# A change to a kernel

A Trainium2 kernel in raw Bass. Each change is traced through the code before it is run; then its result is given, and at the end why.

## The inputs

From the reference program:

~~~python
kernel_name = 'mk_adj_preln_d1_adj_r2_2ffb13'
_drawn_inputs = setup_inputs
def setup_inputs(seed: int=0):
    np.random.seed(seed)
    _w = jnp.asarray
    def _rec_inputs():
        import jax
        import jax.numpy as jnp
        _gk = jax.random.key(seed)
        x = -0.0001538 + 1 * jax.random.normal(jax.random.fold_in(_gk, 1), (64, 128, 384), jnp.float32)
        _a = jax.random.bernoulli(jax.random.fold_in(_gk, 2), 0.125, (64, 128, 128))
        _af = _a.astype(jnp.float32)
        _af = _af * jax.random.uniform(jax.random.fold_in(_gk, 3), (64, 128, 128), jnp.float32, 0.05, 0.999992)
        adj = _af
        return (x, adj)
    x, adj = _rec_inputs()
    def _L0_gnn_setup():
        import jax, jax.numpy as jnp
        import numpy as np
        B, N, D, H = (8, 512, 384, 12)
        HD = D // H
        def _split_heads(x):
            b, n, _ = x.shape
            return x.reshape(b, n, H, HD).transpose(0, 2, 1, 3)
        key = jax.random.key(seed)
        ks = jax.random.split(key, 10)
        input_graph = jax.random.normal(ks[0], (B, N, D), dtype=jnp.float32)
        u = jax.random.uniform(ks[1], (B, N, N), dtype=jnp.float32)
        keep = jax.random.uniform(ks[2], (B, N, N)) < 0.15
        adj = jnp.where(keep, u, 0.0)
        s = 1.0 / np.sqrt(D)
        Wq = jax.random.normal(ks[3], (D, D), dtype=jnp.float32) * s
        bq = jnp.zeros((D,), dtype=jnp.float32)
        Wk = jax.random.normal(ks[4], (D, D), dtype=jnp.float32) * s
        bk = jnp.zeros((D,), dtype=jnp.float32)
        Wv = jax.random.normal(ks[5], (D, D), dtype=jnp.float32) * s
        bv = jnp.zeros((D,), dtype=jnp.float32)
        beta = jnp.asarray(0.1, dtype=jnp.float32)
        return {'input_graph': input_graph, 'adj': adj, 'Wq': Wq, 'bq': bq, 'Wk': Wk, 'bk': bk, 'Wv': Wv, 'bv': bv, 'beta': beta}
    _L0_gnn_all = _L0_gnn_setup()
    _L0_gnn_in = {k: v for k, v in _L0_gnn_all.items() if k in ('Wq', 'bq', 'Wk', 'bk', 'Wv', 'bv', 'beta')}
    del _L0_gnn_all
    return {'x': x, 'adj': adj, 'L0_gnn_Wq': _L0_gnn_in['Wq'], 'L0_gnn_bq': _L0_gnn_in['bq'], 'L0_gnn_Wk': _L0_gnn_in['Wk'], 'L0_gnn_bk': _L0_gnn_in['bk'], 'L0_gnn_Wv': _L0_gnn_in['Wv'], 'L0_gnn_bv': _L0_gnn_in['bv'], 'L0_gnn_beta': _L0_gnn_in['beta']}
def setup_inputs(seed=0):
    import zlib
    import numpy as np
    out = dict(_drawn_inputs(seed))
    spreads = {'L0_gnn_bq': (0.0, 0.8), 'L0_gnn_bk': (0.0, 0.8), 'L0_gnn_bv': (0.0, 0.1)}
    factors = {}
    for name, (base, spread) in spreads.items():
        noise = np.random.default_rng([zlib.crc32(name.encode()), seed]).standard_normal(out[name].shape)
        drawn = base * np.exp(spread * noise) if base else spread * noise
        out[name] = jnp.asarray(drawn.astype(out[name].dtype))
    for name, factor in factors.items():
        out[name] = (out[name] * factor).astype(out[name].dtype)
    return out
~~~

## The kernel

This version passes the check below. Parts that the changes do not touch are left out, as marked.

~~~python
from contextlib import ExitStack
import concourse.bass as bass
from concourse import mybir
F32 = mybir.dt.float32
F32R = mybir.dt.float32r
ALU = mybir.AluOpType
ACT = mybir.ActivationFunctionType
HEADS = 12
GROUP = 4
EPS = 1e-5
MASKED = -9.0e15
LARGEST = 3.4028234663852886e38
TURN = -1.0
MASK_ORDER = [1, 0, 2, 3]
RING = 8
# ... lines 16 to 25 left out
def gnn_attention(nc, x, adj, wq, bq, wk, bk, wv, bv, beta, out):
    B, N, D = x.shape
    HD = D // HEADS
    P = 128
    KC = D // P
    HC = P // HD
    NG = B // GROUP
    SCALE = float(HD) ** -0.5
    assert N == P and D % P == 0 and P % HD == 0 and KC == 3 and HC == 4 and NG == 16
# ... lines 35 to 41 stand in the diff
        def sb(name, shape, dt=F32):
            return ctx.enter_context(nc.sbuf_tensor(name, shape, dt))
        def pb(name, shape):
            return ctx.enter_context(nc.psum_tensor(name, shape, F32))
        def sem(name):
            return ctx.enter_context(nc.semaphore(name))
        w_raw = sb("w_raw", [P, KC, 3 * D])
        w_hi = sb("w_hi", [P, KC, 3 * D], F32R)
        w_lo = sb("w_lo", [P, KC, 3 * D], F32R)
        ident = sb("ident", [P, P])
# ... lines 52 to 54 left out
        bv_rows = sb("bv_rows", [P, D])
# ... lines 56 to 59 left out
        x_ring = sb("x_ring", [P, RING * GROUP * D])
# ... lines 61 to 66 left out
        RUN = 2 * KC * HD
# ... lines 68 to 77 left out
        probs = sb("probs", [P, 2, HC, KC, N])
# ... lines 79 to 86 left out
        probsT = sb("probsT", [P, KC, HC * N])
# ... lines 88 to 95 left out
        PT_ps = pb("PT_ps", [P, 2, 512])
        G_ps = pb("G_ps", [P, 2, 512])
# ... lines 98 to 100 left out
        w_loaded = [sem(f"w_loaded{c}") for c in range(3)]
        bq_loaded, const_loaded = sem("bq_loaded"), sem("const_loaded")
        ident_zeroed, ident_ready = sem("ident_zeroed"), sem("ident_ready")
        consts_set = sem("consts_set")
        w_first = sem("w_first")
        w_hi_ready, w_lo_dve, w_lo_pool = sem("w_hi_ready"), sem("w_lo_dve"), sem("w_lo_pool")
        bq_ready, beta_ready = sem("bq_ready"), sem("beta_ready")
        x_first = [sem(f"x_first{i}") for i in range(GROUP + 3)]
        x_loaded = [sem(f"x_loaded{i}") for i in range(2 * GROUP)]
        adj_loaded = [sem(f"adj_loaded{i}") for i in range(2)]
        bn6_ready, stats_ready, eps_added, rstd_ready = sem("bn6_ready"), sem("stats_ready"), sem("eps_added"), sem("rstd_ready")
        xhat_ready, xhat_by_scalar, shift_ready = sem("xhat_ready"), sem("xhat_by_scalar"), sem("shift_ready")
        hT_in_psum = sem("hT_in_psum")
        rows_written = [sem(f"rows_written{i}") for i in range(2)]
        blocks_moved, hT_ready = [sem(f"blocks_moved{i}") for i in range(2)], sem("hT_ready")
        h_hi_stored, h_lo_stored = sem("h_hi_stored"), sem("h_lo_stored")
        qk_in_psum = sem("qk_in_psum")
        qk_stored = sem("qk_stored")
        mask_ready, bias_ready = sem("mask_ready"), sem("bias_ready")
        v_in_psum, v_stored = sem("v_in_psum"), sem("v_stored")
        scores_in_psum, mask_begun = sem("scores_in_psum"), sem("mask_begun")
        masked_one, masked, masked_four = sem("masked_one"), sem("masked"), sem("masked_four")
        probs_ready = [sem(f"probs_ready{m}") for m in range(KC)]
        probs_rows_written, probs_blocks_moved = sem("probs_rows_written"), [sem(f"probs_blocks_moved{i}") for i in range(2)]
        pT_in_psum = [sem(f"pT_in_psum{m}") for m in range(KC)]
# ... lines 126 to 135 stand in the diff
                self.i, self.off, self.s = i, off, s
                self.static = isinstance(i, int)
                n = 2 * i + off if self.static else FIRST_LOOP
                self.X = n < X_GROUPS
                self.M = X_GROUPS <= n <= NG - 2
                self.T = self.X or self.M
                self.P = 0 <= n <= NG - 1
                self.A = 1 <= n <= NG
                self.E = 0 <= 4 * (n - 1) + s - 1 < B
                self.O = 0 <= 4 * (n - 1) + s - 2 < B
                self.F = self.static and n >= NG
                self.L = self.O and not self.E
# ... lines 148 to 157 stand in the diff
                self.t = self.count(1)
                self.a = self.count(-1)
                self.e = self.a - 1
                self.o = self.a - 2
                if self.static and not self.T:
                    self.t = B
                self.norms, self.act_norms, self.stats = [self.count(2)], ([], [], []), [self.count(2) + 1]
                self.masks, self.parts = [self.count(0)], [s]
                if self.static:
                    if n == -1:
                        self.norms, self.stats = [], [GROUP] if s == GROUP - 1 else []
                    elif n == 0:
# ... lines 170 to 173 left out
                    elif n == 1 and s == 0:
                        self.norms, self.stats, self.masks = [], [12, 13], [3]
                        self.act_norms = [10, 11], [], []
                    elif n == 1 and s == 1:
# ... lines 178 to 192 left out
            def ring(self, d, s):
                half, low = (self.off + d) // 2, (self.off + d) % 2
                return ((self.i + half) % (RING // 2)) * (2 * GROUP * D) + (low * GROUP + s) * D
# ... lines 196 to 199 left out
            def place(self, q):
                if self.static:
                    return q % (2 * GROUP), q % (RING * GROUP) * D
# ... lines 203 to 205 left out
                return (self.par * GROUP + s) % (2 * GROUP), self.ring(2, s) if s < GROUP else self.ring(3, 0)
        def outT_last(m):
            return S_ps[:, m, 0:N]
        def pT_bank(z, m):
# ... lines 210 to 215 stand in the diff
            return isinstance(q, int) and GROUP <= q < 3 * GROUP
        def wait_xhat(eng, q):
            if by_scalar(q):
                eng.wait_ge(xhat_by_scalar, q - GROUP + 1)
            elif isinstance(q, int) and q < GROUP:
# ... lines 221 to 223 left out
        def started(count):
            return not isinstance(count, int) or count > 0
# ... lines 226 to 228 left out
        def hT_bank(z, s):
            return PT_ps[:, s % 2, 0:D] if z.P else S_ps[:, s, 0:D]
        def hT_of(z, s):
            return hT[:, s % 2, :] if z.M else hT_bank(z, s)
        def all_slots(body):
            for n in range(-1, NG + 1):
# ... lines 235 to 253 left out
        def _(sp):
            def load_first(q):
                sp.dma_start(x_ring[:, q * D:(q + 1) * D], x[q, :, :]).then_inc(x_first[q], 16)
            def load_weights(c, w, first, last, landed):
                sp.dma_start(w_raw[:, :, c * D + first:c * D + last], w.rearrange("(k p) n -> p k n", p=P)[:, :, first:last]).then_inc(landed, 16)
# ... lines 259 to 263 left out
            with nc.allow_non_contiguous_dma(reason="bias columns, once"):
                sp.dma_start(bq_raw[:, :], bq.rearrange("(m p) -> p m", p=P)).then_inc(bq_loaded, 16)
            load_first(GROUP + 1)
            load_weights(1, wk, 0, D, w_loaded[1])
            with nc.allow_non_contiguous_dma(reason="bias columns, once"):
                sp.dma_start(bk_col[:, :], bk.rearrange("(m p) -> p m", p=P)).then_inc(const_loaded, 16)
            sp.dma_start(x_ring[:, (GROUP + 2) * D:2 * GROUP * D].rearrange("p (s d) -> p s d", s=GROUP - 2), x_v[:, 1, 2:, :]).then_inc(x_first[GROUP + 2], 16)
            sp.dma_start(bv_rows[:, :], bv.rearrange("(a n) -> a n", a=1).broadcast_to([P, D])).then_inc(const_loaded, 16)
            sp.dma_start(beta_col[:, :], beta.rearrange("(a n) -> a n", a=1).broadcast_to([P, 1])).then_inc(const_loaded, 16)
            load_weights(2, wv, 0, D, w_loaded[2])
            def write_rows(pair):
                sp.dma_start(xhat_rows[pair, :, :], xhat_blocks[:, pair * HC * RUN:(pair + 1) * HC * RUN]).then_inc(rows_written[pair], 16)
            def read_blocks(pair, first, last):
                at = pair * HC * RUN
                for c in range(first, last):
                    came = xhat_rows[pair, :, c * RUN:(c + 1) * RUN].rearrange("(r p) n -> p r n", r=HC)
                    goes = xhat_moved[c * HD:(c + 1) * HD, at:at + HC * RUN].rearrange("p (r n) -> p r n", r=HC)
                    sp.dma_start(goes, came).then_inc(blocks_moved[pair], 16)
            def load_ahead(z):
                if z.T and z.s == 1:
                    if started(z.groups(0)):
                        sp.wait_ge(bias_ready, z.count(0) - 1)
                    sp.dma_start(adj_in[(z.par + 1) % 2][:, :, :],
                                 adj_v[:, bass.ds(z.groups(1), 1), :, :].rearrange("q g s k -> q (g s) k")).then_inc(adj_loaded[(z.par + 1) % 2], 16)
                if not (z.static and z.groups(3) >= NG):
                    if z.s == 0 and not (z.static and z.groups(0) <= 0):
                        sp.wait_ge(stats_ready, z.count(2))
                    for q in LOADS[z.s]:
                        sp.dma_start(x_ring[:, bass.ds(z.ring(3, q), D)],
                                     x_v[:, bass.ds(z.groups(3), 1), q, :].rearrange("t g d -> t (g d)")).then_inc(x_loaded[(z.par + 1) % 2 * GROUP + q], 16)
            def read_probs(z):
                sp.wait_ge(probs_rows_written, 16 * (z.e + 1))
                for c in range(HC):
                    came = probs_rows[(z.s - 1) % 2, :, c * FOUR:(c + 1) * FOUR].rearrange("(r p) n -> p r n", r=HC)
                    goes = probs_moved[c * HD:(c + 1) * HD, (z.s - 1) % 2, :].rearrange("p (r n) -> p r n", r=HC)
                    sp.dma_start(goes, came).then_inc(probs_blocks_moved[(z.s - 1) % 2], 16)
            def read_out(z, first, last):
                half = z.s // 2
                if first == 0:
                    sp.wait_ge(out_rows_written, 16 * z.pairs_written())
                for b in range(first, last):
                    came = out_rows[half, :, b * SIX:(b + 1) * SIX].rearrange("(j p) n -> p j n", j=HC)
                    goes = out_moved[b * HD:(b + 1) * HD, half, :].rearrange("p (j n) -> p j n", j=HC)
                    sp.dma_start(goes, came).then_inc(out_blocks_moved[half], 16)
            def write_probs(z):
                sp.wait_ge(probs_ready[0], z.a + 1)
                sp.dma_start(probs_rows[z.s % 2, :, :], probs_blocks[:, :]).then_inc(probs_rows_written, 16)
            def slot(z):
                first = z.static and z.groups(0) == 0
                begin = z.static and z.groups(0) == 1
                if first:
                    load_ahead(z)
                if begin:
                    if z.s == 0:
                        write_probs(z)
                        read_blocks(0, 0, HC)
# ... lines 320 to 326 stand in the diff
                if z.M and z.s == 0:
                    wait_xhat(sp, z.count(1) + GROUP - 1)
                    write_rows(1)
                if out_here:
                    read_out(z, 0, 1)
                if xhat_here and z.s == GROUP - 1:
                    sp.wait_ge(rows_written[0], 16 * z.groups(1))
                    if not first:
                        read_blocks(0, 0, 2)
                if z.M and z.s == 1:
                    sp.wait_ge(rows_written[1], 16 * z.groups(0))
                    read_blocks(1, 0, 2)
                if z.R and not begin:
                    read_probs(z)
                if out_here:
# ... lines 342 to 346 left out
                if z.W and z.s % 2 == 1:
                    half = 1 - z.s // 2
                    sp.wait_ge(outT_stored, z.o + 1)
                    sp.dma_start(out_rows[half, :, :], out_blocks[half]).then_inc(out_rows_written, 16)
# ... lines 351 to 357 stand in the diff
                    load_ahead(z)
                if z.L:
                    for m in range(KC):
                        sp.wait_ge(third_ready, m + 1)
                        sp.dma_start(out[z.o, :, m * P:(m + 1) * P], y[:, GROUP - 1, m * P:(m + 1) * P]).then_inc(out_written[GROUP - 1], 16)
            slots(sp, slot)
            for place in range(GROUP):
                sp.wait_ge(out_written[place], 16 * (NG if place < GROUP - 1 else NG + KC - 1))
        @block.gpsimd
        def _(pool):
            nc.gpsimd.memset(minus_half[:, :], -0.5).then_inc(consts_set, 1)
            nc.gpsimd.memset(eps_col[:, :], EPS).then_inc(consts_set, 1)
            nc.gpsimd.memset(ident[:, :], 0.0).then_inc(ident_zeroed, 1)
            pool.wait_ge(ident_zeroed, 1)
            nc.gpsimd.affine_select(out=ident[:, :], in_=ident[:, :], compare_op=ALU.not_equal, fill=1.0, base=0,
                                    pattern=[[-1, P]], channel_multiplier=1).then_inc(ident_ready, 1)
            pool.wait_ge(consts_set, 2)
            def deviation(q, s):
                pool.wait_ge(stats_ready, q + 1)
                nc.gpsimd.tensor_tensor(var_eps[:, s:s + 1], meanvar[:, s, 1:2], eps_col[:, :], ALU.add).then_inc(eps_added, 1)
# ... lines 378 to 390 left out
            def quotient(z, d):
                pool.wait_ge(rinv_ready, z.o + 1 - d)
                back = z.s - 2 - d
                place, half = back % GROUP, back // 2 % 2
                pool.wait_ge(out_blocks_moved[half], 16 * HC * (z.written(d) + 1))
                came = out_moved[:, half, :].rearrange("p (j s n) -> p s j n", j=HC, s=2)[:, z.s % 2 ^ d % 2, :, :].rearrange("p j (m d) -> p j m d", m=KC)
                if started(z.written(d)):
                    pool.wait_ge(out_written[place], 16 * z.written(d))
                nc.gpsimd.tensor_tensor(y[:, place, :].rearrange("p (j m d) -> p j m d", j=HC, m=KC), came,
                                        rinv[:, place, :].rearrange("p (j m) -> p j m", m=KC).unsqueeze(3).broadcast_to([P, HC, KC, HD]),
                                        ALU.mult).then_inc(moved_normalised, 1)
            def slot(z):
                if z.static and z.T and not z.P and z.s == 0:
# ... lines 404 to 408 left out
                for d in z.moved + z.turned:
                    back = z.s - 2 - d
                    at = z.ring(back // GROUP - 1, back % GROUP)
                    if d in z.moved:
                        quotient(z, d)
                        pool.wait_ge(moved_normalised, z.o + 1 - d)
# ... lines 415 to 421 stand in the diff
                        weights_low(KC + z.s)
            slots(pool, slot)
        @block.scalar
        def _(act):
            split = iter(SPLIT_ORDER)
            def weights_high():
                part = next(split)
                act.wait_ge(w_loaded[part // KC] if part else w_first, 16)
# ... lines 430 to 437 stand in the diff
                    act.wait_ge(masked, z.e + 1)
                    if started(z.e - 1):
                        act.wait_ge(rinv_ready, z.e - 1)
                for j in range(HC):
# ... lines 442 to 448 stand in the diff
                else:
                    act.wait_ge(masked, z.a + 1)
                if started(z.a - 1):
                    act.wait_ge(rinv_ready, z.a - 1)
# ... lines 453 to 456 left out
                for j in range(HC):
                    last = nc.scalar.activation(blocks[:, j, :, :], probs[:, a, j, 0, :].rearrange("p (c e) -> p c e", c=HC), ACT.Exp,
                                                bias=negmax[:, a, j * KC:j * KC + 1], scale=TURN, accum_out=rowsum[:, a, j:j + 1])
                last.then_inc(probs_ready[0], 1)
            def store_probsT(z, m):
                act.wait_ge(pT_in_psum[m], transposed(z, m))
# ... lines 463 to 468 stand in the diff
                    act.wait_ge(scores_in_psum, z.count(-1) - z.s)
                if u < KC:
                    nc.scalar.activation(qk[z.par][:, u, :], G_ps[:, u % 2, :], ACT.Identity, bias=bq_scaled[:, u:u + 1],
                                         scale=TURN * SCALE).then_inc(qk_stored, 1)
                else:
                    nc.scalar.activation(qk[z.par][:, u, :], G_ps[:, u % 2, :], ACT.Identity,
                                         bias=bk_col[:, u - KC:u - KC + 1]).then_inc(qk_stored, 1)
            def normalise(z, q):
                s, at = z.place(q)
                act.wait_ge(shift_ready, q - GROUP + 1)
                if q < 2 * GROUP:
                    act.wait_ge(hT_in_psum, q - 3)
                    goes, came = xhat[:, s % GROUP, :], x_ring[:, at:at + D]
                else:
                    goes, came = blocks_of(xhat_blocks, s % GROUP), x_ring[:, at:at + D].rearrange("p (k c e) -> p c k e", k=KC, c=HC)
                nc.scalar.activation(goes, came, ACT.Identity, bias=shift[:, s:s + 1], scale=rstd[:, s:s + 1]).then_inc(xhat_by_scalar, 1)
            def high_part(z, s):
# ... lines 486 to 489 left out
                if z.A:
                    act.wait_ge(v_in_psum, z.a - z.s + (s + 1))
                nc.scalar.activation(h_hi[(z.par + 1) % 2][:, :, s * N:(s + 1) * N],
                                     hT_of(z, s).rearrange("p (k t) -> p k t", k=KC), ACT.Relu).then_inc(h_hi_stored, 1)
            def slot(z):
                if z.L:
                    act.wait_ge(third_pv, KC)
                    nc.scalar.copy(outT[:, (KC - 1) * N:], outT_last(KC - 1)).then_inc(third_outT[KC - 1], 1)
                for q in z.act_norms[0]:
                    normalise(z, q)
                if z.T and not z.P:
                    high_part(z, z.s)
# ... lines 502 to 517 stand in the diff
                for q in z.act_norms[1]:
                    normalise(z, q)
                if z.Q:
                    exponentials_ahead(z)
                if z.X and z.P and z.between:
                    high_part(z, z.s)
# ... lines 524 to 535 stand in the diff
                if z.X and z.P and not z.between:
                    high_part(z, z.s)
                for q in z.act_norms[2]:
                    normalise(z, q)
                if z.static and z.T and not z.P and z.s == 1:
                    weights_high()
                if z.static and z.T and not z.P and z.s == GROUP - 1:
# ... lines 543 to 546 left out
                if z.static and z.P and z.groups(0) == 0 and z.s < GROUP - 1:
# ... lines 548 to 553 left out
        def _(dve):
# ... lines 555 to 558 left out
            def moments(q, at, s):
                nc.vector.bn_stats(bn6[:, s, :], x_ring[:, bass.ds(at, D)]).then_inc(bn6_ready, 1)
# ... lines 561 to 563 left out
            def normalise(z, q):
                s, at = z.place(q)
# ... lines 566 to 583 left out
            def mask_terms(q):
                par, place = q // GROUP % 2, q % GROUP
# ... lines 586 to 589 left out
                nc.vector.tensor_scalar(mask_term[:, :], adj_in[par][:, place, :], 0.0, TURN * MASKED, ALU.is_le, ALU.mult).then_inc(mask_ready, 1)
            def mask_bias(q):
                par, place = q // GROUP % 2, q % GROUP
# ... lines 593 to 597 left out
                nc.vector.scalar_tensor_tensor(out=bias[par][:, place, :], in0=adj_in[par][:, place, :], scalar=beta_turned[:, 0:1],
                                               in1=mask_term[:, :], op0=ALU.mult, op1=ALU.add).then_inc(bias_ready, 1)
            def store_outT(z):
                dve.wait_ge(pv_done, z.o + 1)
                if z.W:
                    if z.s % 2 == 0 and started(z.pairs_written() - 1):
                        dve.wait_ge(out_rows_written, 16 * (z.pairs_written() - 1))
                    nc.vector.transpose(out_blocks[1 - z.s // 2].rearrange("p (b s m d) -> p s m b d", b=HC, s=2, m=KC)[:, z.s % 2, :, :, :],
                                        outT_ps.rearrange("p (m b e) -> p m b e", m=KC, b=HC)).then_inc(outT_stored, 1)
                    return
                if z.o > FIRST_F:
# ... lines 609 to 620 stand in the diff
                dve.wait_ge(bias_ready, z.a + 1)
                if started(z.a - 1):
                    dve.wait_ge(pT_in_psum[2], z.a - 1)
                dve.wait_ge(scores_in_psum, z.a + 1).then_inc(mask_begun, 1)
                def one(j, m):
                    return nc.vector.tensor_tensor_reduce(probs[:, a, j, m, :], S_ps[:, j, m * N:(m + 1) * N], bias[(z.par + 1) % 2][:, z.s, :],
                                                          1.0, LARGEST, ALU.add, ALU.min, negmax[:, a, j * KC + m:j * KC + m + 1])
                if z.first_a:
                    for j in MASK_ORDER:
                        last = one(j, 0)
                    last.then_inc(masked_four, 1)
                for j, signal in zip(MASK_ORDER, (masked_one, None, None, masked)):
                    for m in range(1 if z.first_a else 0, KC):
                        last = one(j, m)
                    if signal is not None:
                        last.then_inc(signal, 1)
            def quotient(z):
                dve.wait_ge(rinv_ready, z.o + 1)
                dve.wait_ge(out_in_psum, z.o - FIRST_F + 1)
                place = (z.s - 2) % GROUP
                if started(z.written(0)):
                    dve.wait_ge(out_written[place], 16 * z.written(0))
                nc.vector.tensor_tensor(y[:, place, :].rearrange("p (h d) -> p h d", d=HD), out_ps.rearrange("p (h d) -> p h d", d=HD),
                                        rinv[:, place, :].unsqueeze(2).broadcast_to([P, HEADS, HD]), ALU.mult).then_inc(normalised, 1)
            def add_bv(z):
                dve.wait_ge(v_in_psum, z.a + 1)
                if started(z.a - 1):
                    dve.wait_ge(pv_done, z.a - 1)
                nc.vector.tensor_tensor(v[:, z.s % 2, :], v_ps, bv_rows[:, :], ALU.add).then_inc(v_stored, 1)
            def store_probsT(z, m):
                dve.wait_ge(pT_in_psum[m], transposed(z, m))
                dve.wait_ge(pv_done, z.e)
                nc.vector.tensor_copy(probsT[:, m, :], pT_bank(z, m)).then_inc(pT_stored[m], 1)
            def transpose_probs(z):
                dve.wait_ge(probs_blocks_moved[(z.s - 1) % 2], 64 * (z.moved_before() + 1))
                if started(z.e):
                    dve.wait_ge(pv_done, z.e)
                nc.vector.transpose(probsT[:, 0, :].rearrange("p (j r e) -> p r j e", j=HC, r=HC),
                                    probs_moved[:, (z.s - 1) % 2, :].rearrange("p (r j e) -> p r j e", r=HC, j=HC)).then_inc(pT_stored[0], 1)
            def last_output(z):
                reciprocals(z)
                dve.wait_ge(out_in_psum, z.o - FIRST_F)
                for m in range(KC - 1):
                    dve.wait_ge(third_pv, m + 1)
                    nc.vector.tensor_copy(outT[:, m * N:(m + 1) * N], outT_last(m)).then_inc(third_outT[m], 1)
                dve.wait_ge(out_written[GROUP - 1], 16 * z.written(0))
                dve.wait_ge(rinv_ready, z.o + 1)
                x_last = x_ring[:, z.place(z.o)[1]:z.place(z.o)[1] + D]
                for m in range(KC):
                    cols, hs = slice(m * P, (m + 1) * P), slice(m * HC, (m + 1) * HC)
                    dve.wait_ge(third_out, m + 1)
                    nc.vector.tensor_tensor(y[:, GROUP - 1, cols].rearrange("p (h d) -> p h d", d=HD), outT_last(m).rearrange("p (h d) -> p h d", d=HD),
                                            rinv[:, GROUP - 1, hs].unsqueeze(2).broadcast_to([P, HC, HD]), ALU.mult).then_inc(third_normalised, 1)
                    dve.wait_ge(third_normalised, m + 1)
                    nc.vector.tensor_tensor(y[:, GROUP - 1, cols], y[:, GROUP - 1, cols], x_last[:, cols], ALU.add).then_inc(third_ready, 1)
            def slot(z):
                if z.static and z.T and not z.P:
                    if z.s == 0:
                        for q in range(GROUP):
                            dve.wait_ge(x_first[q], 16)
                            moments(q, q * D, q)
                            statistics(q, q)
                            if q > 0:
                                normalise(z, q - 1)
                        low_part(z, 0)
                        normalise(z, GROUP - 1)
                        weights_low(0)
# ... lines 688 to 693 stand in the diff
                    mask(z)
                if z.O:
                    store_outT(z)
                if z.M:
                    for p in z.parts:
                        transpose_blocks(z, p)
                for q in z.norms:
# ... lines 701 to 719 stand in the diff
                if first and 0 < z.s < GROUP - 1:
                    weights_low(2 * KC + z.s - 1)
                values_here = z.A and z.P and not z.closing and not z.first_a
                for n, q in enumerate(z.stats):
                    s, at = z.place(q)
                    if q <= GROUP + 2:
                        dve.wait_ge(x_first[q], 16)
                    elif q >= 2 * GROUP:
                        dve.wait_ge(x_loaded[q % (2 * GROUP)], 16 * (q // (2 * GROUP)))
                    moments(q, at, s)
# ... lines 730 to 759 left out
        def _(pe):
# ... lines 761 to 764 left out
            def project(z, u, first, last):
                pairs = [t for k in range(KC) for t in terms(z.par, k, slice(u * P, (u + 1) * P), slice(0, GROUP * N))]
                if first == 0:
# ... lines 768 to 771 left out
                    elif z.static and z.groups(0) == 0:
# ... lines 773 to 775 left out
                for n in range(first, last):
                    mm = nc.tensor.matmul(G_ps[:, u % 2, :], pairs[n][0], pairs[n][1], start=(n == 0), stop=(n == len(pairs) - 1))
                if last == len(pairs):
                    mm.then_inc(qk_in_psum, 1)
            def scores(z):
                if started(z.a):
                    pe.wait_ge(masked, z.a)
                    pe.wait_ge(v_stored, z.a)
                ts = slice(z.s * N, (z.s + 1) * N)
                qk_a = qk[(z.par + 1) % 2]
                for m in range(KC):
                    if z.s == 0 and m != 1:
                        pe.wait_ge(qk_stored, z.units(m // 2 - 1))
                    for j in range(HC):
                        rs = slice(j * HD, (j + 1) * HD)
                        last = nc.tensor.matmul(S_ps[:, j, m * N:(m + 1) * N], qk_a[rs, m, ts], qk_a[rs, KC + m, ts],
                                                start=True, stop=True, tile_position=(j * HD, 0))
# ... lines 793 to 801 stand in the diff
                        h = j * KC + m if z.W else m * HC + j
                        last = nc.tensor.matmul(outT_ps[j * HD:(j + 1) * HD, m * N:(m + 1) * N], v[:, z.s % 2, h * HD:(h + 1) * HD],
                                                probsT[:, h // HC, h % HC * N:(h % HC + 1) * N], start=True, stop=True, tile_position=(0, j * HD))
                last.then_inc(pv_done, 1)
            def transpose_probs(z, m):
                pe.wait_ge(probs_ready[m], z.e + 1)
                if z.F:
                    pe.wait_ge(pT_stored[1 if z.e == B - GROUP and m == 0 else m], z.e)
                elif m == 1 and started(z.e):
                    pe.wait_ge(pT_stored[1], z.e)
                elif m == 2 and started(z.e):
                    pe.wait_ge(outT_stored, z.e)
                for j in range(HC):
                    last = nc.tensor.transpose(pT_bank(z, m)[:, j * N:(j + 1) * N], probs[:, (z.s - 1) % 2, j, m, :], ident[:, :])
                last.then_inc(pT_in_psum[m], 1)
            def transpose_out(z):
                pe.wait_ge(outT_stored, z.o + 1)
                for m in range(KC):
                    last = nc.tensor.transpose(out_ps[:, m * N:(m + 1) * N], outT[:, m * N:(m + 1) * N], ident[:, :])
                last.then_inc(out_in_psum, 1)
            def values(z):
                pe.wait_ge(masked_one, z.a + 1)
                if z.static and z.a == 0:
                    pe.wait_ge(w_lo_dve, 1 + KC)
                pairs = [(hh, ww) for k in range(KC)
                         for ww, hh in terms((z.par + 1) % 2, k, slice(2 * D, 3 * D), slice(z.s * N, (z.s + 1) * N))]
                for n, (hh, ww) in enumerate(pairs):
                    last = nc.tensor.matmul(v_ps, hh, ww, start=(n == 0), stop=(n == len(pairs) - 1))
                last.then_inc(v_in_psum, 1)
            def transpose_xhat(z):
# ... lines 832 to 834 left out
                for k in range(KC):
                    last = nc.tensor.transpose(hT_bank(z, z.s)[:, k * N:(k + 1) * N], xhat[:, z.s, k * P:(k + 1) * P], ident[:, :])
                last.then_inc(hT_in_psum, 1)
# ... lines 838 to 853 stand in the diff
            def slot(z):
                if z.L:
                    last_output(z)
                    return
# ... lines 858 to 870 stand in the diff
                    warm(WARM[z.s])
                    transpose_xhat(z)
                    if z.s == GROUP - 1:
                        warm(WARM[GROUP])
                if z.A:
                    scores(z)
                if z.O:
                    probs_times_v(z)
# ... lines 879 to 886 left out
                if z.A:
                    values(z)
# ... lines 889 to 916 left out
~~~

## The check

Each version is built for the chip and then run in the instruction-level simulator with its race detector on. The run must end, and the outputs must be finite and agree with the reference within bounds. A version can fail by a data race, a semaphore race, a deadlock, NaN or inf, wrong values, a read of memory that it has not written, or a refusal by the build. The simulator fills memory that was never written with NaN and refuses most reads of bytes that still belong to an earlier tile.

## Change 1, to the kernel above

~~~diff
--- before.py
+++ after.py
@@ -35,7 +35,7 @@
     FIRST_LOOP, LAST_LOOP = 4, NG - 5
     ACT_LOOP, PE_LOOP = (2, NG - 3), (2, NG - 1)
     X_GROUPS = 1
-    FIRST_F = B - GROUP - 2
+    FIRST_F = B - GROUP
     x_v = x.rearrange("(g s) t d -> t g s d", s=GROUP)
     adj_v = adj.rearrange("(g s) q k -> q g s k", s=GROUP)
     with ExitStack() as ctx:
@@ -126,10 +126,11 @@
         pT_stored = [sem(f"pT_stored{m}") for m in range(KC)]
         pv_done, outT_stored, out_in_psum = sem("pv_done"), sem("outT_stored"), sem("out_in_psum")
         out_rows_written, out_blocks_moved = sem("out_rows_written"), [sem(f"out_blocks_moved{i}") for i in range(2)]
-        rinv_ready, y_ready = sem("rinv_ready"), sem("y_ready")
+        rinv_ready, y_ready, turned_ready = sem("rinv_ready"), sem("y_ready"), sem("turned_ready")
         moved_normalised, normalised = sem("moved_normalised"), sem("normalised")
         third_pv, third_outT, third_out = sem("third_pv"), [sem(f"third_outT{m}") for m in range(KC)], sem("third_out")
         third_normalised, third_ready = sem("third_normalised"), sem("third_ready")
+        last_exp, last_pT, last_stored = sem("last_exp"), sem("last_pT"), sem("last_stored")
         out_written = [sem(f"out_written{i}") for i in range(GROUP)]
         class Slot:
             def __init__(self, i, off, s):
@@ -148,10 +149,13 @@
                 self.first_f = first_f = n == NG and s == 0
                 self.R = self.E and (first_f or not self.F)
                 self.Q = self.A and self.P
-                self.W = self.O and not self.F
-                self.moved = [3] * (4 * (n - 1) + s - 5 >= 0 and (first_f or not self.F)) + [2, 1] * first_f
-                self.pairs_before = 4 * (n - 1) + s - 2 > 0
-                self.turned = [0] * (self.F and self.O and not self.L)
+                self.W = self.O and 4 * (n - 1) + s - 2 < FIRST_F
+                self.moved = [3] * (4 * (n - 1) + s - 5 >= 0 and (first_f or not self.F))
+                if n == NG and s % 2 == 1:
+                    self.moved = [3, 2]
+                self.back = self.O and s % 2 == 0 and 0 < 4 * (n - 1) + s - 2 <= FIRST_F
+                self.turned = [0] * (self.O and not self.W and not self.L)
+                self.before_f = self.static and n == NG - 1 and s == GROUP - 1
                 self.between = s >= 2
                 self.closing = self.P and s == GROUP - 1
                 self.par = off % 2
@@ -210,6 +214,10 @@
             if z.F:
                 return (PT_ps[:, 0, :], G_ps[:, 0, :], G_ps[:, 1, :])[m]
             return PT_ps[:, m - 1, :]
+        def last_four(z, m):
+            return z.F and not z.A and m == KC - 1
+        def last_bank(half):
+            return (G_ps if half == 0 else PT_ps)[:, 1 - half, 0:2 * N]
         def transposed(z, m):
             return z.e + 1 - (B - GROUP if m == 0 else 0)
         def by_scalar(q):
@@ -320,7 +328,7 @@
                     else:
                         read_probs(z)
                 xhat_here = not (z.static and not 0 <= z.groups(0) <= NG - 3)
-                out_here = z.W and z.s % 2 == 0 and z.pairs_before or z.first_f
+                out_here = z.back
                 if xhat_here and z.s == 2:
                     wait_xhat(sp, z.count(2) - 1)
                     write_rows(0)
@@ -351,7 +359,10 @@
                 if z.Q and not (begin and z.s == 0):
                     write_probs(z)
                 for d in z.moved + z.turned:
-                    sp.wait_ge(y_ready, z.o + 1 - d)
+                    if d in z.moved:
+                        sp.wait_ge(y_ready, z.o + 1 - d)
+                    else:
+                        sp.wait_ge(turned_ready, z.o + 1 - FIRST_F)
                     place = (z.s - 2 - d) % GROUP
                     sp.dma_start(out[bass.ds(z.o - d, 1), :, :].rearrange("b t d -> t (b d)"), y[:, place, :]).then_inc(out_written[place], 16)
                 if not first:
@@ -415,7 +426,8 @@
                     else:
                         pool.wait_ge(normalised, z.o + 1 - FIRST_F)
                     place = back % GROUP
-                    nc.gpsimd.tensor_tensor(y[:, place, :], y[:, place, :], x_ring[:, bass.ds(at, D)], ALU.add).then_inc(y_ready, 1)
+                    nc.gpsimd.tensor_tensor(y[:, place, :], y[:, place, :], x_ring[:, bass.ds(at, D)],
+                                            ALU.add).then_inc(y_ready if d in z.moved else turned_ready, 1)
                 for n, q in enumerate(z.stats):
                     deviation(q, z.place(q)[0])
                     if n == 0 and z.static and z.P and z.groups(0) == 0 and z.s < GROUP - 1:
@@ -430,8 +442,8 @@
                 ws = slice(part * P, (part + 1) * P)
                 nc.scalar.copy(w_hi[:, :, ws], w_raw[:, :, ws]).then_inc(w_hi_ready, 1)
             weights_high()
-            def exponentials(z, m):
-                e = (z.s - 1) % 2
+            def exponentials(z, m, ahead=0):
+                e = (z.s - 1 + ahead) % 2
                 if z.static and z.e == 0 and m == 1:
                     act.wait_ge(masked, 1)
                 if m == 0:
@@ -442,7 +454,10 @@
                     p = probs[:, e, j, m, :]
                     last = nc.scalar.activation(p, p, ACT.Exp, bias=negmax[:, e, j * KC + m:j * KC + m + 1], scale=TURN,
                                                 accum_out=rowsum[:, e, m * HC + j:m * HC + j + 1])
-                last.then_inc(probs_ready[m], 1)
+                    if last_four(z, m):
+                        last.then_inc(last_exp, 1)
+                if not last_four(z, m):
+                    last.then_inc(probs_ready[m], 1)
             def exponentials_ahead(z):
                 if z.first_a:
                     act.wait_ge(masked_four, 1)
@@ -463,6 +478,11 @@
                 if (z.F or m == 1) and started(z.e):
                     act.wait_ge(pv_done, z.e)
                 nc.scalar.copy(probsT[:, m, :], pT_bank(z, m)).then_inc(pT_stored[m], 1)
+            def store_last_four(z):
+                act.wait_ge(pv_done, z.e)
+                for half in range(2):
+                    act.wait_ge(last_pT, half + 1)
+                    nc.scalar.copy(probsT[:, KC - 1, half * 2 * N:(half + 1) * 2 * N], last_bank(half)).then_inc(last_stored, 1)
             def store_qk(z, u):
                 act.wait_ge(qk_in_psum, z.units(u + 1))
                 if started(z.count(-1) - z.s):
@@ -502,16 +522,17 @@
                 if z.E:
                     if not z.R:
                         exponentials(z, 0)
-                    exponentials(z, 1)
-                    if z.A and not z.R:
-                        store_probsT(z, 0)
+                    if not z.first_f:
+                        exponentials(z, 1)
                 if z.P:
                     for u in STORE_0[z.s]:
                         store_qk(z, u)
                 if z.E:
                     exponentials(z, 2)
                     if z.F and not z.A:
-                        store_probsT(z, 2)
+                        store_last_four(z)
+                    elif z.F and not z.R:
+                        store_probsT(z, 0)
                 if z.P:
                     for u in STORE_1[z.s]:
                         store_qk(z, u)
@@ -524,12 +545,15 @@
                 if z.P:
                     for u in STORE_Q[z.s]:
                         store_qk(z, u)
+                if z.before_f:
+                    exponentials(z, 1, ahead=1)
                 if z.M:
                     for s in z.parts:
                         high_part(z, s)
                 if z.R:
                     store_probsT(z, 1)
-                    store_probsT(z, 2)
+                    if not z.F:
+                        store_probsT(z, 2)
                 if z.P:
                     for u in STORE_2[z.s]:
                         store_qk(z, u)
@@ -609,12 +633,12 @@
                     dve.wait_ge(out_in_psum, z.o - FIRST_F)
                 nc.vector.tensor_copy(outT[:, :], outT_ps).then_inc(outT_stored, 1)
             def reciprocals(z):
-                dve.wait_ge(probs_ready[2], z.o + 1)
-                if not z.F or z.o < FIRST_F + GROUP:
-                    if started(z.o - 3):
-                        dve.wait_ge(moved_normalised, z.o - 3)
+                if z.L:
+                    dve.wait_ge(last_exp, HC)
                 else:
-                    dve.wait_ge(normalised, z.o - 3 - FIRST_F)
+                    dve.wait_ge(probs_ready[2], z.o + 1)
+                if started(z.o - 3):
+                    dve.wait_ge(moved_normalised, z.o - 3)
                 nc.vector.reciprocal(rinv[:, (z.s - 2) % GROUP, :], rowsum[:, z.s % 2, :]).then_inc(rinv_ready, 1)
             def mask(z):
                 a = z.s % 2
@@ -688,6 +712,13 @@
                 if z.L:
                     last_output(z)
                     return
+                if z.F and not z.A:
+                    store_probsT(z, 0)
+                    store_outT(z)
+                    reciprocals(z)
+                    store_probsT(z, 1)
+                    quotient(z)
+                    return
                 if z.O and not z.F:
                     reciprocals(z)
                 if z.A:
@@ -701,19 +732,14 @@
                     normalise(z, q)
                 if z.first_a:
                     add_bv(z)
-                if z.F and z.O:
+                if z.F and z.A:
                     reciprocals(z)
-                if z.F and z.A:
                     add_bv(z)
-                if z.F and z.A:
-                    quotient(z)
+                    if not z.W:
+                        quotient(z)
                     if not z.R:
                         store_probsT(z, 1)
-                        store_probsT(z, 2)
-                elif z.F:
-                    store_probsT(z, 0)
-                    store_probsT(z, 1)
-                    quotient(z)
+                    store_probsT(z, 2)
                 if z.T and not z.P and z.s > 0:
                     low_part(z, z.s)
                 first = z.static and z.groups(0) == 0
@@ -793,9 +819,14 @@
                 last.then_inc(scores_in_psum, 1)
             def probs_times_v(z):
                 pe.wait_ge(v_stored, z.o + 1)
-                if z.F and z.o > FIRST_F:
-                    pe.wait_ge(normalised, z.o - FIRST_F)
+                if z.F:
+                    if z.o > FIRST_F:
+                        pe.wait_ge(normalised, z.o - FIRST_F)
+                    else:
+                        pe.wait_ge(outT_stored, z.o)
                 pe.wait_ge(pT_stored[0], z.o + 1)
+                if z.F:
+                    pe.wait_ge(pT_stored[1], z.o + 1)
                 pe.wait_ge(pT_stored[2], z.o + 1)
                 for m in range(KC):
                     for j in range(HC):
@@ -838,16 +869,36 @@
             def warm(count):
                 for _ in range(count):
                     nc.tensor.matmul(G_ps[:, 1, 0:P], ident[:, :], ident[:, :], start=True, stop=True)
+            def third_times_v(m, heads):
+                for j in heads:
+                    h = m * HC + j
+                    last = nc.tensor.matmul(outT_last(m)[j * HD:(j + 1) * HD, :], v[:, (B - 1) % 2, h * HD:(h + 1) * HD],
+                                            probsT[:, m, j * N:(j + 1) * N], start=True, stop=True, tile_position=(0, j * HD))
+                return last
+            def transpose_last_two(z, half):
+                pe.wait_ge(pT_stored[0 if half else KC - 1], z.e + half)
+                for n in range(2):
+                    j = 2 * half + n
+                    pe.wait_ge(last_exp, j + 1)
+                    last = nc.tensor.transpose(last_bank(half)[:, n * N:(n + 1) * N], probs[:, (z.s - 1) % 2, j, KC - 1, :], ident[:, :])
+                last.then_inc(last_pT, 1)
+            def last_probs(z):
+                transpose_probs(z, 0)
+                probs_times_v(z)
+                transpose_probs(z, 1)
+                transpose_last_two(z, 0)
+                transpose_out(z)
+                pe.wait_ge(v_stored, z.e + 1)
+                pe.wait_ge(pT_stored[0], z.e + 1)
+                third_times_v(0, range(HC)).then_inc(third_pv, 1)
+                transpose_last_two(z, 1)
+                pe.wait_ge(pT_stored[1], z.e + 1)
+                third_times_v(1, range(HC)).then_inc(third_pv, 1)
             def last_output(z):
-                pe.wait_ge(v_stored, z.o + 1)
-                pe.wait_ge(normalised, z.o - FIRST_F)
-                for m in range(KC):
-                    pe.wait_ge(pT_stored[m], z.o + 1)
-                    for j in range(HC):
-                        h = m * HC + j
-                        last = nc.tensor.matmul(outT_last(m)[j * HD:(j + 1) * HD, :], v[:, z.s % 2, h * HD:(h + 1) * HD],
-                                                probsT[:, m, j * N:(j + 1) * N], start=True, stop=True, tile_position=(0, j * HD))
-                    last.then_inc(third_pv, 1)
+                pe.wait_ge(last_stored, 1)
+                third_times_v(KC - 1, (0, 1))
+                pe.wait_ge(last_stored, 2)
+                third_times_v(KC - 1, (2, 3)).then_inc(third_pv, 1)
                 for m in range(KC):
                     pe.wait_ge(third_outT[m], 1)
                     nc.tensor.transpose(outT_last(m), outT[:, m * N:(m + 1) * N], ident[:, :]).then_inc(third_out, 1)
@@ -858,13 +909,16 @@
                 if z.F:
                     if z.A:
                         scores(z)
+                    if not z.A:
+                        last_probs(z)
+                        return
                     probs_times_v(z)
                     if not z.R:
                         transpose_probs(z, 0)
-                    if z.A:
-                        values(z)
+                    values(z)
                     transpose_probs(z, 1)
-                    transpose_out(z)
+                    if not z.W:
+                        transpose_out(z)
                     transpose_probs(z, 2)
                     return
                 if z.X and not z.P:
~~~

### Trace

1. The hunks in order.
- `FIRST_F` goes from 58 to 60.
- New semaphores: `turned_ready`, `last_exp`, `last_pT`, `last_stored`.
- `W`, `moved`, `turned` are redefined; `back` and `before_f` are added.
- `last_four` is added, and `last_bank` names G_ps bank 1 and PT_ps bank 0, 256 columns each.
- SP: `out_here = z.back`, and two y semaphores.
- Pool: splits its increment the same way.
- ACT: `ahead`, a per-head `last_exp`, `store_last_four`, moved stores.
- DVE: new waits in `reciprocals`, a new slot 17.0, and store 2 taken from ACT.
- PE: more waits in `probs_times_v`, then `last_probs` and a shorter `last_output`.

2. Slot numbers, with a=4(n-1)+s, e=a-1, o=a-2. Slot 16.0 has a=60, e=59, o=58; 16.1 has o=59; 16.2 o=60; 16.3 o=61; 17.0 e=63, o=62; 17.1 is L with o=63. `W` now holds through o=59, so 60, 61 and 62 turn on PE and 63 is the special last one.

3. Is every output stored once? `moved` gives 54 at 15.3, 55 at 16.0, 56 and 57 at 16.1, 58 and 59 at 16.3. `turned` gives 60, 61, 62. `y_ready` reaches 60 and `turned_ready` 3. SP waits 59 and 60 on the first at 16.3, then 2 on the second. Place 3 gets 15 stores plus 3, matching `NG + KC - 1` = 18. Each of the others gets 16. The counts agree.

4. Does the pair 58/59 travel? SP at 16.1 has s odd and W, half=1, waits `outT_stored` 60 and writes `out_rows[1]`. `back` at 16.2 (o=60) reads half 1. `out_moved` half 1 held 54/55; SP waited for `y_ready` 56 at 16.0, so it is free. Pool at 16.3 has back=-2 and -1, half=(-1)%2=1, places 2 and 3, selectors 1^1=0 and 1^0=1: right. At 16.1 back=-4 and -3 give half 0, places 0 and 1. The bodies of `written` and `pairs_written` are left out; the same calls served crossing values of d before.

5. rinv and y reuse. `reciprocals` waits `moved_normalised` o-3: 57 for 60, 58 for 61, 59 for 62, 60 for 63. Pool reaches 58 in slot 16.1 and 60 in 16.3, before 17.0 and 17.1 need them. Pool's `turned` at 16.2 needs only `normalised` 1, which DVE gives at 16.2 after `out_written[0]` for output 56, issued in 16.1. No cycle there. For 62, `out_written[2]` covers output 58, which SP issues first in 16.3.

6. The early exponential. At 15.3 ACT runs `exponentials(z, 1, ahead=1)`: buffer (3-1+1)%2=1, which is 59's. `exponentials_ahead` on the same queue has already waited `masked` 60 and `rinv_ready` 58, so both the masked scores and rowsum 1 are settled. Slot 16.0 skips m=1, so `probs_ready[1]` still counts one per element, 64 in all.

7. Could `pT_stored` be a semaphore race, since engines swap? Index 2: ACT gives 59, DVE gives the 60th at 16.0 after `pv_done` 59, and that matmul waited `pT_stored[2]` 59. Index 1: ACT through 60, DVE from 61 after `pv_done` 60, whose matmul now waits `pT_stored[1]` 60. Index 0: DVE through 60, ACT 61 to 63 after `pv_done` 60, then DVE 64 after `pv_done` 63, which waited 63. Each switch is ordered. The added index 1 wait also covers the read of probsT at o=59, where store 2 on DVE no longer follows store 1 on ACT.

8. PSUM in 16.x. For o=58, 59, 60 `probs_times_v` waits `outT_stored` o, so the preceding outT_ps read has ended; for 61 and 62 it waits `normalised` 1 and 2. The aliases `outT_ps` and `out_ps` are left out. Neither fits the banks used by scores, since `scores` for 63 never waited for a quotient, nor G, which T1 and T2 rewrite. The waits fit PT_ps bank 1.

9. Slot 17.0 on PE. T0(63) enters PT_ps bank 0 after `pT_stored[0]` 63. Matmuls for 62 follow; T1 takes G bank 0 after 63. Half 0 takes G bank 1 after `pT_stored[2]` 63 and `last_exp` 1, 2. `transpose_out` waits `outT_stored` 63. `third_times_v(0)` waits `v_stored` 64 and `pT_stored[0]` 64. Half 1 writes PT_ps bank 0, free by that same 64.

10. Does 17.0 deadlock? DVE: store 0 needs `pT_in_psum[0]` 63+1-60=4 and `pv_done` 63, both from PE before any wait on it. Then store_outT (`out_in_psum` 2), reciprocal (`probs_ready[2]` 63), store 1, quotient (`out_in_psum` 3). ACT needs `masked` 64 and `rinv_ready` 62, issues four `last_exp`, then waits `last_pT` 1 and 2. PE's `last_pT` 1 needs ACT only for what it issues before those waits, `last_exp` among it, and 2 needs DVE's store 0. All proceed.

11. Was the dropped `normalised` wait protecting S_ps? Third writes banks 0, 1, 2. `mask(63)` ended before `probs_ready[0]` 64, and add_bv(63) before `v_stored` 64, so the score and value readers are done. The last quotient reads out_ps, outside S_ps by step 8. The Trainium skill's PSUM page makes any two engines on one bank and quadrant at once an error; here ACT reads G bank 1 or PT bank 0 while PE writes S banks, PT bank 1 or the other half's bank, and DVE's read of PT bank 0, store 0, ends before half 1 enters that bank. While ACT reads one of its banks, that bank is disjoint from those of both.

12. 17.1. `last_exp` 4 covers all rowsum 1 writes on ACT's strict FIFO. `out_in_psum` 3 frees outT before its columns are overwritten; ACT's third column copy waits `third_pv` 3, which PE raises after `transpose_out`. v index (B-1)%2=1 matches slot 16.3, and `last_stored` 1, 2 gate the two halves of probsT 2. Nobody waits on the missing 64th `probs_ready[2]` or `pT_stored[2]`.

13. Values: non-W heads h=m*HC+j match probsT and rowsum order; x_ring rows for 58, 61, 62 resolve to groups 14, 15, 15. No fault is found. The riskiest access is half 1 in PT_ps bank 0 over T0(63), closed by `pT_stored[0]` at 64. What remains is the left-out aliases and counting helpers. The forecast is a pass.

Verdict before the run: it passes the check (chance of passing: 83 in 100).

### Result

The version passed the check. It also gave the right result on a Trainium2 chip.

## Why change 1 passed

A near version failed with a data race:

~~~text
PsumBankConflict: PSUM bank conflict (core 0): PE WRITE(G_ps) and the earlier Activation READ(G_ps) both use PSUM bank 7, partitions 0-31, and nothing orders them: the earlier instruction is Activation instruction #1069 and engine PE is only synchronized with Activation instructions through #1067.
Prior Instruction I-2229 : ACT TensorCopy wait:S[last_pT]>=1 out=[dt.float32@probsT_set+1024:[[1536, 128], [1, 256]]] in=[dt.float32@G_ps_set+512:[[1024, 128], [1, 256]]]  update:S[last_stored]++1
[cut]
~~~

From that version to this one:

~~~diff
--- before.py
+++ after.py
@@ -217,4 +217,6 @@
         def last_four(z, m):
             return z.F and not z.A and m == KC - 1
+        def last_bank(half):
+            return (G_ps if half == 0 else PT_ps)[:, 1 - half, 0:2 * N]
         def transposed(z, m):
             return z.e + 1 - (B - GROUP if m == 0 else 0)
@@ -480,7 +482,6 @@
                 act.wait_ge(pv_done, z.e)
                 for half in range(2):
-                    cols = slice(half * 2 * N, (half + 1) * 2 * N)
                     act.wait_ge(last_pT, half + 1)
-                    nc.scalar.copy(probsT[:, KC - 1, cols], pT_bank(z, KC - 1)[:, cols]).then_inc(last_stored, 1)
+                    nc.scalar.copy(probsT[:, KC - 1, half * 2 * N:(half + 1) * 2 * N], last_bank(half)).then_inc(last_stored, 1)
             def store_qk(z, u):
                 act.wait_ge(qk_in_psum, z.units(u + 1))
@@ -875,10 +876,10 @@
                                             probsT[:, m, j * N:(j + 1) * N], start=True, stop=True, tile_position=(0, j * HD))
                 return last
-            def transpose_last_four(z, heads):
-                for j in heads:
+            def transpose_last_two(z, half):
+                pe.wait_ge(pT_stored[0 if half else KC - 1], z.e + half)
+                for n in range(2):
+                    j = 2 * half + n
                     pe.wait_ge(last_exp, j + 1)
-                    if j == 0:
-                        pe.wait_ge(pT_stored[KC - 1], z.e)
-                    last = nc.tensor.transpose(pT_bank(z, KC - 1)[:, j * N:(j + 1) * N], probs[:, (z.s - 1) % 2, j, KC - 1, :], ident[:, :])
+                    last = nc.tensor.transpose(last_bank(half)[:, n * N:(n + 1) * N], probs[:, (z.s - 1) % 2, j, KC - 1, :], ident[:, :])
                 last.then_inc(last_pT, 1)
             def last_probs(z):
@@ -886,10 +887,10 @@
                 probs_times_v(z)
                 transpose_probs(z, 1)
-                transpose_last_four(z, (0, 1))
+                transpose_last_two(z, 0)
                 transpose_out(z)
                 pe.wait_ge(v_stored, z.e + 1)
                 pe.wait_ge(pT_stored[0], z.e + 1)
                 third_times_v(0, range(HC)).then_inc(third_pv, 1)
-                transpose_last_four(z, (2, 3))
+                transpose_last_two(z, 1)
                 pe.wait_ge(pT_stored[1], z.e + 1)
                 third_times_v(1, range(HC)).then_inc(third_pv, 1)
~~~

The tightest place is the last element's third block in slot 17.0, where PE transposes two heads while ACT copies the previous two out. `last_bank(half)` puts half 0 in `G_ps[:, 1, 0:2 * N]` and half 1 in `PT_ps[:, 0, 0:2 * N]`, so PE's second pair writes another bank than the one ACT is reading.

The near version kept both halves in `pT_bank(z, KC - 1)`, which is `G_ps[:, 1, :]`. Its message names ACT `TensorCopy` I-2229, waiting `last_pT` 1, reading `G_ps` and adding to `last_stored`, against a PE write to `G_ps` in bank 7. That write is likely a transpose of heads 2 and 3: PE waited only `last_exp` there, and ACT raises all four `last_exp` before that copy. The columns differ, but the deciding rule, in the message and the Trainium skill's PSUM page, goes by bank and quadrant.

Moving half 1 needs PT_ps bank 0 to be empty of block 0 of element 63. `pe.wait_ge(pT_stored[0 if half else KC - 1], z.e + half)` asks for `pT_stored[0]` at 64, which DVE's `store_probsT(z, 0)` raises in 17.0. Half 0 asks for `pT_stored[2]` at 63, which DVE's `store_probsT(z, 2)` raises in 16.3 with the last earlier read of G_ps bank 1.

The trace in hindsight. The forecast was right. Steps 9 to 11 decided it: they give each half its bank and name the 64 and 63 that free them, the very point on which the near version failed.

Step 8 infers from the waits where `outT_ps` and `out_ps` lie, their definitions being left out, and step 11's claim about the last quotient leans on that. Step 4 trusts the unseen bodies of `written` and `pairs_written`, and step 13 the x_ring indexing. The pass settles these doubts as far as the simulator checks, and the chip gave the right result too.

To carry over. When a PSUM block is split so that one engine fills the second half while another reads the first, check that the halves lie in different banks or that a wait orders the accesses, and that the newly used bank's last reader is waited for with the right count.
